# A change to a kernel

A Trainium2 kernel in raw Bass. Each change is traced through the code before it is run; then its result is given, and at the end why.

## The inputs

From the reference program:

~~~python
kernel_name = 'mk_prb_d1_jaxref_r8_58dbd1'
_drawn_inputs = setup_inputs
def setup_inputs(seed: int=0):
    np.random.seed(seed)
    _w = jnp.asarray
    def _L0_attn_setup():
        import jax, jax.numpy as jnp
        import numpy as np
        import math
        H = 16
        EPS = 1e-05
        key = jax.random.key(seed)
        ks = jax.random.split(key, 4)
        B, T, D = (2, 256, 128)
        s = 1.0 / math.sqrt(D)
        return {'x': jax.random.normal(ks[0], (B, T, D), dtype=jnp.float32), 'ln_g': jnp.ones((D,), jnp.float32), 'ln_b': jnp.zeros((D,), jnp.float32), 'Wq': jax.random.normal(ks[1], (D, D), jnp.float32) * s, 'bq': jnp.zeros((D,), jnp.float32), 'Wk': jax.random.normal(ks[2], (D, D), jnp.float32) * s, 'bk': jnp.zeros((D,), jnp.float32), 'Wv': jax.random.normal(ks[3], (D, D), jnp.float32) * s, 'bv': jnp.zeros((D,), jnp.float32)}
    _L0_attn_in = _L0_attn_setup()
    def _L0_ffn_setup():
        import jax, jax.numpy as jnp
        import numpy as np
        B, S, DIM = (2, 256, 128)
        HID = 256
        E, NSH, TOPK = (8, 2, 2)
        def _ffn(x, w1, w2, w3):
            return jax.nn.silu(x @ w1.T) * (x @ w3.T) @ w2.T
        key = jax.random.key(seed)
        ks = jax.random.split(key, 8)
        sc = 0.02
        return {'x': jax.random.normal(ks[0], (B, S, DIM), jnp.float32), 'router_w': jax.random.normal(ks[1], (E, DIM), jnp.float32) * sc, 'expert_bias': jnp.zeros((E,), jnp.float32), 'w1': jax.random.normal(ks[2], (E, HID, DIM), jnp.float32) * sc, 'w3': jax.random.normal(ks[3], (E, HID, DIM), jnp.float32) * sc, 'w2': jax.random.normal(ks[4], (E, DIM, HID), jnp.float32) * sc, 'sw1': jax.random.normal(ks[5], (NSH, HID, DIM), jnp.float32) * sc, 'sw3': jax.random.normal(ks[6], (NSH, HID, DIM), jnp.float32) * sc, 'sw2': jax.random.normal(ks[7], (NSH, DIM, HID), jnp.float32) * sc}
    _L0_ffn_in = _L0_ffn_setup()
    _d = {'L0_attn_x': _L0_attn_in['x'], 'L0_attn_ln_g': _L0_attn_in['ln_g'], 'L0_attn_ln_b': _L0_attn_in['ln_b'], 'L0_attn_Wq': _L0_attn_in['Wq'], 'L0_attn_bq': _L0_attn_in['bq'], 'L0_attn_Wk': _L0_attn_in['Wk'], 'L0_attn_bk': _L0_attn_in['bk'], 'L0_attn_Wv': _L0_attn_in['Wv'], 'L0_attn_bv': _L0_attn_in['bv'], 'L0_ffn_router_w': _L0_ffn_in['router_w'], 'L0_ffn_expert_bias': _L0_ffn_in['expert_bias'], 'L0_ffn_w1': _L0_ffn_in['w1'], 'L0_ffn_w3': _L0_ffn_in['w3'], 'L0_ffn_w2': _L0_ffn_in['w2'], 'L0_ffn_sw1': _L0_ffn_in['sw1'], 'L0_ffn_sw3': _L0_ffn_in['sw3'], 'L0_ffn_sw2': _L0_ffn_in['sw2']}
    _x0 = _d['L0_attn_x']
    _d['L0_attn_x'] = jax.random.normal(jax.random.fold_in(jax.random.key(seed), 1), (16, 512, 128), dtype=_x0.dtype)
    del _x0
    return _d
def setup_inputs(seed=0):
    import zlib
    import numpy as np
    out = dict(_drawn_inputs(seed))
    spreads = {'L0_attn_ln_g': (1.0, 0.6),
     'L0_attn_ln_b': (0.0, 0.391),
     'L0_attn_bq': (0.0, 2.0),
     'L0_attn_bk': (0.0, 2.0),
     'L0_attn_bv': (0.0, 0.401),
     'L0_ffn_expert_bias': (0.0, 0.8)}
    factors = {'L0_ffn_router_w': 8.0,
     'L0_ffn_w1': 8.0,
     'L0_ffn_w3': 8.0,
     'L0_ffn_w2': 8.0,
     'L0_ffn_sw1': 4.926,
     'L0_ffn_sw3': 4.899,
     'L0_ffn_sw2': 4.91}
    for name, (base, spread) in spreads.items():
        noise = np.random.default_rng([zlib.crc32(name.encode()), seed]).standard_normal(out[name].shape)
        drawn = base * np.exp(spread * noise) if base else spread * noise
        out[name] = jnp.asarray(drawn.astype(out[name].dtype))
    for name, factor in factors.items():
        out[name] = (out[name] * factor).astype(out[name].dtype)
    return out
~~~

## The kernel

This version passes the check below. Parts that the changes do not touch are left out, as marked.

~~~python
from contextlib import ExitStack
import concourse.bass as bass
from concourse import mybir
from concourse.bass import OrderedEngineSet
F32 = mybir.dt.float32
F32R = mybir.dt.float32r
U32 = mybir.dt.uint32
ALU = mybir.AluOpType
ACT = mybir.ActivationFunctionType
AX_X = mybir.AxisListType.X
P = 128
EPS = 1e-5
TERMS = 4
GROUP = 4
# ... lines 15 to 25 left out
def prenorm_attention_moe(nc, x, vecs, wqkv, experts, router, router_bias, rank, tile_no, tri, ident_in, out):
    B, T, D = x.shape
    E = router.shape[1]
    NE = experts.shape[1]
    HID = experts.shape[2] // 3
    NB = T // P
    TB = B * NB
    HC = HID // P
    HEADS = 16
    DH = D // HEADS
    GROUPS = HEADS // GROUP
    SCALE = float(DH) ** -0.5
    ROWS = DH * TERMS
    G_ALL = B * GROUPS
    TILES = (TOP_K * B * T + E * (T - 1)) // T
    SPARE = TILES - TOP_K * B
    REGION = B * T + T
    SLOTS = E * REGION + SPARE * T
    assert D == P and ROWS * GROUP == P and T == 512 and B % 2 == 0 and GROUPS == 4 and NB == 4
    assert tile_no.shape[0] >= TILES >= B
    def scratch(name, shape):
        return nc.dram_tensor(name, shape, F32, kind="Internal").ap()
# ... lines 48 to 50 left out
    with ExitStack() as outer:
        def keep(name, shape, dt):
            return outer.enter_context(nc.sbuf_tensor(name, shape, dt))
        ident = keep("ident", [P, P], F32)
# ... lines 55 to 63 left out
        before = keep("before", [P, P], F32)
# ... lines 65 to 73 left out
def attention_block(nc, env):
    vecs, wqkv, out = (env[k] for k in ("vecs", "wqkv", "out"))
    B, T, D, NB, DH, HEADS, GROUPS, ROWS, G_ALL, SCALE = (
        env[k] for k in ("B", "T", "D", "NB", "DH", "HEADS", "GROUPS", "ROWS", "G_ALL", "SCALE"))
    routed_dram, base_dram, ident, ones, xn_all, r2_all, picks, slots = (
        env[k] for k in ("routed_dram", "base_dram", "ident", "ones", "xn", "r2", "picks", "slots"))
    UNITS = GROUP * NB
    STEPS = UNITS // 2
    SLOTS_S = 4
    HALF = T // 2
    PV_LAG = 3
    PAIR_ROWS = DH + 1
    with ExitStack() as ctx:
        def sb(name, shape, dt):
            return ctx.enter_context(nc.sbuf_tensor(name, shape, dt))
        def sem(name):
            return ctx.enter_context(nc.semaphore(name))
        vec = sb("vec", [P, 5], F32)
        bq_scaled = sb("bq_scaled", [P, 1], F32)
        wp_raw = sb("wp_raw", [P, 3, D], F32)
        wp_hi = sb("wp_hi", [P, 3, D], F32R)
        wp_lo = sb("wp_lo", [P, 3, D], F32R)
        xa = sb("xa", [P, NB, D], F32)
        slot = sb("slot_tile", [P, TOP_K, NB], U32)
        pick = sb("pick_tile", [P, TOP_K, NB], F32)
        routed = sb("routed", [P, TOP_K, NB, D], F32)
        base = sb("base", [P, 2, NB, D], F32)
        total = sb("total", [P, 2, NB, D], F32)
        xaT = sb("xaT", [P, T], F32)
        xaT_hi = sb("xaT_hi", [P, T], F32R)
        xaT_lo = sb("xaT_lo", [P, T], F32R)
        qT = sb("qT", [P, T], F32)
        kT = sb("kT", [P, T], F32)
        vT = sb("vT", [P, T], F32)
        q_terms = sb("q_terms", [P, 2, TERMS, T], F32R)
        k_terms = sb("k_terms", [P, 2, TERMS, T], F32R)
# ... lines 110 to 117 stand in the diff
        fence = sb("fence", [P, 1], F32)
        attn = sb("attn", [P, 2, NB, D], F32)
        ps_s = ctx.enter_context(nc.psum_tensor("ps_s", [P, SLOTS_S, T], F32))
        ps_t = ctx.enter_context(nc.psum_tensor("ps_t", [P, BANKS, T], F32))
        ps_out = ctx.enter_context(nc.psum_tensor("ps_out", [P, T], F32))
        params_loaded = sem("params_loaded")
        consts_ready = sem("consts_ready")
        terms_set = sem("terms_set")
        xa_ready = sem("xa_ready")
        picked = sem("picked")
        gathered = [sem("gathered0"), sem("gathered1")]
        base_loaded = [sem("base_loaded0"), sem("base_loaded1")]
        total_step = sem("total_step")
        total_stored = [sem("total_stored0"), sem("total_stored1")]
        xa_hi_ready = sem("xa_hi_ready")
        xa_lo_ready = sem("xa_lo_ready")
        hi_terms = sem("hi_terms")
        lo_terms = sem("lo_terms")
        stacks_loaded = [sem(f"stacks_loaded{g}") for g in range(GROUPS)]
        shift_loaded = sem("shift_loaded")
        s_filled = sem("s_filled")
        s_freed = sem("s_freed")
        t_filled = sem("t_filled")
        t_freed = sem("t_freed")
        pv_done = sem("pv_done")
        oT_ready = sem("oT_ready")
        recip_ready = sem("recip_ready")
        PARAM_DMAS = 2
        TOTAL = TOP_K + 3
        block = ctx.enter_context(nc.Block())
        EXTRA = {(0, 6): "vt", (1, 4): "xa", (2, 4): "q", (3, 0): "k", (3, 4): "v"}
# ... lines 149 to 156 stand in the diff
        def at_start(b, g=0):
            return fixed(b) and b == 0 and g == 0
        def at_end(b, g=3):
            return fixed(b) and b == B - 1 and g == GROUPS - 1
        def prepares(b):
            return not fixed(b) or b < B - 2
        def has_next(b):
            return not fixed(b) or b < B - 1
        def ahead(b, g):
            return not fixed(b) or b * GROUPS + g + 2 < G_ALL
        def extra_at(b, g, s):
            kind = EXTRA.get((g, s))
            if kind == "vt":
                return kind if has_next(b) else None
            return kind if kind and prepares(b) else None
        def t_base(b):
            if fixed(b) and b == B - 1:
                return LEAD_T + (B - 2) * PER_T + GROUPS * UNITS + 1
            return b * PER_T + LEAD_T
        def t_off(b, g, k):
            extras = sum(1 for at in EXTRA if at < (g, k // 2) and extra_at(b, *at))
            return g * UNITS + k + extras
        def t_bank(b, off):
            return ((t_base(b) if fixed(b) else 0) + off) % BANKS
        def prep_unit(kind, n):
            if fixed(n) and n < 2 and (kind, n) != ("vt", 1):
                at = n * len(LEAD_KINDS) + LEAD_KINDS.index(kind)
                return at, at % BANKS
            b = n - 1 if kind == "vt" else n - 2
            (g, s), = [at for at, name in EXTRA.items() if name == kind]
            off = t_off(b, g, 2 * s + 1) + 1
            return t_base(b) + off, t_bank(b, off)
        def s_slots(b):
            uses = []
            for g in range(GROUPS):
# ... lines 192 to 199 stand in the diff
        def s_use(b, par, kind, g, k=0):
            off = s_slots(b).index((kind, g, k))
            if fixed(b):
# ... lines 203 to 208 stand in the diff
        def other_pair(k):
            return (k + 2) % GROUP
        def batches(eng, body):
            body(0, 0)
            body(1, 1)
            with hinted_loop(nc, eng, 1, B // 2 - 1) as pair:
                body(pair * 2, 0)
                body(pair * 2 + 1, 1)
            body(B - 2, 0)
            body(B - 1, 1)
        def half(b, par):
            return b // 2 if fixed(b) else (b - par) // 2
        @block.sync
        def _(sp):
            sp.dma_start(vec[:, :], vecs).then_inc(params_loaded, 16)
            sp.dma_start(wp_raw[:, :, :], wqkv).then_inc(params_loaded, 16)
            def load_base(n, par):
                if not (fixed(n) and n < 2):
                    sp.wait_ge(total_step, (n - 1) * TOTAL)
                src = base_dram[n] if fixed(n) else base_dram[bass.ds(n, 1)].rearrange("o p n d -> (o p) n d")
                sp.dma_start(base[:, par], src).then_inc(base_loaded[par], 16)
            def store_total(n, par):
                sp.wait_ge(total_step, n * TOTAL + TOTAL)
                dst = out[n] if fixed(n) else out[bass.ds(n, 1)].rearrange("o t d -> (o t) d")
                sp.dma_start(dst.rearrange("(n p) d -> p n d", p=P), total[:, par]).then_inc(total_stored[par], 16)
            def load_stacks(n, par, g):
                sp.wait_ge(lo_terms, n * 2 + 2)
                rows = GROUP * DH
                for stack, terms in ((k_stack, k_terms), (q_stack, q_terms)):
                    sp.dma_start(stack[:, g, :].bitcast(F32),
                                 terms[g * rows:(g + 1) * rows, par].bitcast(F32)).then_inc(stacks_loaded[g], 16)
            def load_shift(g, par, freed):
# ... lines 241 to 257 stand in the diff
                        store_total(b - 1, 1 - par)
                    if has_next(b):
                        sp.wait_ge(t_filled, t_base(b) + (t_off(b, g, UNITS - 1) + 1))
                        load_stacks(b + 1, 1 - par, g)
            batches(sp, body)
            store_total(B - 1, (B - 1) % 2)
            for stored in total_stored:
                sp.wait_ge(stored, 8 * B)
        @block.gpsimd
        def _(pool):
            def wide(v):
                return v.rearrange("p (n o) -> p n o", o=1).broadcast_to([P, NB, D])
            def scale_xn(n):
                if not (fixed(n) and n == 0):
                    pool.wait_ge(t_filled, prep_unit("xa", n - 1)[0] + 1)
                pool.tensor_tensor(xa[:, :, :], xn_all[:, bass.ds(n * NB, NB), :],
                                   wide(r2_all[:, bass.ds(n * NB, NB)]), ALU.mult).then_inc(xa_ready, 1)
            def take_picks(n):
                for k in range(TOP_K):
                    pool.tensor_copy(slot[:, k, :], slots[k][:, bass.ds(n * NB, NB)]).then_inc(picked, 1)
                    pool.tensor_copy(pick[:, k, :], picks[k][:, bass.ds(n * NB, NB)]).then_inc(picked, 1)
            def gather(n):
                pool.wait_ge(picked, n * (2 * TOP_K) + 2 * TOP_K)
                pool.tensor_tensor(fence[:, :], fence[:, :], fence[:, :], ALU.mult)
                for k in range(TOP_K):
                    for t in range(NB):
                        pool.indirect_dma_start(routed[:, k, t, :], None, routed_dram,
                                                bass.IndirectOffsetOnAxis(ap=slot[:, k, t:t + 1], axis=0)
                                                ).then_inc(gathered[k], 16)
            def add_up(n, par):
                step = n * TOTAL
                for k in range(TOP_K):
                    pool.wait_ge(gathered[k], n * (16 * NB) + 16 * NB)
                    pool.tensor_tensor(routed[:, k], routed[:, k], wide(pick[:, k, :]), ALU.mult).then_inc(total_step, 1)
                pool.wait_ge(base_loaded[par], (half(n, par) + 1) * 16)
                if not (fixed(n) and n < 2):
# ... lines 294 to 298 left out
                pool.wait_ge(s_freed, out_use(n + 1, 1 - par, 0)[0] + 1)
                pool.wait_ge(total_step, step + (TOP_K + 2))
                pool.tensor_tensor(total[:, par], total[:, par], attn[:, par], ALU.add).then_inc(total_step, 1)
            def split_xa(n):
                if not (fixed(n) and n == 0):
                    pool.wait_ge(t_freed, prep_unit("xa", n)[0] + 1)
                    pool.wait_ge(t_filled, prep_unit("v", n - 1)[0] + 1)
                    pool.tensor_tensor(xaT_hi[:, :], xaT[:, :], ones[:, 0:1].broadcast_to([P, T]),
                                       ALU.mult).then_inc(xa_hi_ready, 1)
# ... lines 308 to 310 left out
            def split_q(n, par):
                if not (fixed(n) and n == 0):
                    pool.wait_ge(t_freed, prep_unit("q", n)[0] + 1)
                    pool.tensor_tensor(q_terms[:, par, HI_SLOTS_Q[0]:HI_SLOTS_Q[1] + 1, :],
                                       qT[:, :].rearrange("p (o t) -> p o t", o=1).broadcast_to([P, 2, T]),
                                       ones[:, 0:1].rearrange("p (o t) -> p o t", o=1).broadcast_to([P, 2, T]),
                                       ALU.mult).then_inc(hi_terms, 1)
# ... lines 318 to 320 left out
            def split_k(n, par):
                if not (fixed(n) and n == 0):
                    pool.wait_ge(t_freed, prep_unit("k", n)[0] + 1)
                    pool.tensor_tensor(k_terms[:, par, HI_SLOTS_K[0]:HI_SLOTS_K[1] + 1:2, :],
                                       kT[:, :].rearrange("p (o t) -> p o t", o=1).broadcast_to([P, 2, T]),
                                       ones[:, 0:1].rearrange("p (o t) -> p o t", o=1).broadcast_to([P, 2, T]),
                                       ALU.mult).then_inc(hi_terms, 1)
# ... lines 328 to 341 left out
            def body(b, par):
                if not at_start(b):
# ... lines 344 to 346 left out
                if not at_start(b):
# ... lines 348 to 352 left out
                    split_k(b + 2, par)
            batches(pool, body)
            take_picks(B - 1)
            gather(B - 1)
            add_up(B - 1, (B - 1) % 2)
        @block.tensor
        def _(pe):
            def t_free(unit):
                if not (fixed(unit) and unit < BANKS):
                    pe.wait_ge(t_freed, unit - (BANKS - 1))
            def s_free(use):
                if not (fixed(use) and use < SLOTS_S):
                    pe.wait_ge(s_freed, use - (SLOTS_S - 1))
            def turn_blocks(dst, src):
                for t in range(NB):
                    last = pe.transpose(dst[:, t * P:(t + 1) * P], src[:, t, :], ident[:, :])
                return last
            def prep(kind, n):
                unit, at = prep_unit(kind, n)
                if kind == "xa":
                    pe.wait_ge(xa_ready, n + 1)
                    t_free(unit)
                    turn_blocks(ps_t[:, at, :], xa).then_inc(t_filled, 1)
                elif kind == "vt":
                    pe.wait_ge(t_freed, prep_unit("v", n)[0] + 1)
                    t_free(unit)
                    turn_blocks(ps_t[:, at, :], vT[:, :].rearrange("p (n q) -> p n q", q=P)).then_inc(t_filled, 1)
                else:
                    w = "qkv".index(kind)
                    pe.wait_ge(xa_lo_ready, n + 1)
                    t_free(unit)
                    pe.matmul(ps_t[:, at, :], wp_hi[:, w, :], xaT_hi[:, :], start=True, stop=False)
                    pe.matmul(ps_t[:, at, :], wp_hi[:, w, :], xaT_lo[:, :], start=False, stop=False)
                    pe.matmul(ps_t[:, at, :], wp_lo[:, w, :], xaT_hi[:, :], start=False, stop=True).then_inc(t_filled, 1)
            def scores(use, at, g, k):
                n, j = k // GROUP, other_pair(k)
                s_free(use)
                rows = slice(j * ROWS, (j + 1) * ROWS)
                pe.matmul(ps_s[:, at, :], q_stack[rows, g, n * P:(n + 1) * P], k_stack[rows, g, :],
                          start=True, stop=True, tile_position=(j * ROWS, 0)).then_inc(s_filled, 1)
            def scores_turned(b, g, k):
                m, j = k // GROUP, k % GROUP
                off = t_off(b, g, k)
                t_free(t_base(b) + off)
                rows = slice(j * ROWS, (j + 1) * ROWS)
                pe.matmul(ps_t[:, t_bank(b, off), :], k_stack[rows, g, m * P:(m + 1) * P], q_stack[rows, g, :],
                          start=True, stop=True, tile_position=(j * ROWS, 0)).then_inc(t_filled, 1)
            def values(b, g, par, m, h):
                pe.wait_ge(t_freed, t_base(b) + (t_off(b, g, m * GROUP + GROUP - 1) + 1))
                even = g % 2 == 0
                if even and m == 0 and h == 0 and not at_start(b, g):
                    pe.wait_ge(oT_ready, b * 2 + g // 2)
                c0 = PAIR_ROWS if even else 0
                cols = slice(h * HALF, (h + 1) * HALF)
                for j in range(GROUP):
                    mm = pe.matmul(ps_out[j * ROWS:j * ROWS + 2 * PAIR_ROWS, cols],
                                   v_one[:, par, m, g * GROUP + j, c0:c0 + 2 * PAIR_ROWS],
# ... lines 410 to 418 stand in the diff
                turn_blocks(ps_s[:, at, :], oT[:, :].rearrange("p (n q) -> p n q", q=P)).then_inc(s_filled, 1)
            prep("xa", 0)
            pe.wait_ge(params_loaded, 16 * PARAM_DMAS)
            pe.wait_ge(consts_ready, 3)
            for kind in ("q", "k", "v", "vt"):
                prep(kind, 0)
            use = 0
            for G in range(2):
                pe.wait_ge(stacks_loaded[G], 32)
# ... lines 428 to 436 stand in the diff
            def body(b, par):
                for g in range(GROUPS):
                    G = b * GROUPS + g
                    g2 = (g + 2) % GROUPS
                    pe.wait_ge(shift_loaded, G * (16 * GROUP) + 16 * GROUP)
                    if ahead(b, g):
                        pe.wait_ge(stacks_loaded[g2], (b + (1 + (g + 2) // GROUPS)) * 32)
                    for s in range(STEPS):
                        scores_turned(b, g, 2 * s)
                        scores_turned(b, g, 2 * s + 1)
                        if ahead(b, g):
                            for k in (2 * s, 2 * s + 1):
                                scores(*s_use(b, par, "unit", g, k), g2, k)
                        m, h = divmod(s - PV_LAG, 2)
                        if m >= 0:
                            values(b, g, par, m, h)
                        elif g > 0:
# ... lines 454 to 462 stand in the diff
                        if kind:
                            prep(kind, b + (1 if kind == "vt" else 2))
            batches(pe, body)
            for s in range(PV_LAG):
                m, h = divmod(s - PV_LAG, 2)
                values(B - 1, GROUPS - 1, (B - 1) % 2, m + NB, h)
            turn_output(*out_use(B, 0, 0), B * 2)
        @block.scalar
        def _(act):
            act.wait_ge(params_loaded, 16 * PARAM_DMAS)
            def empty(kind, n):
                unit, at = prep_unit(kind, n)
                act.wait_ge(t_filled, unit + 1)
                first = fixed(n) and n == 0
                if kind == "xa":
                    if not first:
                        act.wait_ge(xa_lo_ready, n)
                    op = act.activation(xaT[:, :], ps_t[:, at, :], ACT.Identity, bias=vec[:, 1:2], scale=vec[:, 0:1])
                elif kind == "q":
                    if not first:
                        act.wait_ge(lo_terms, n * 2 - 1)
                    op = act.activation(qT[:, :], ps_t[:, at, :], ACT.Identity, bias=bq_scaled[:, :], scale=SCALE)
                elif kind == "k":
                    if not first:
                        act.wait_ge(lo_terms, n * 2)
                    op = act.activation(kT[:, :], ps_t[:, at, :], ACT.Identity, bias=vec[:, 3:4])
                else:
                    op = act.activation(vT[:, :], ps_t[:, at, :], ACT.Identity, bias=vec[:, 4:5])
                op.then_inc(t_freed, 1)
            def place_values(n, par):
                unit, at = prep_unit("vt", n)
                act.wait_ge(t_filled, unit + 1)
                act.activation(v_one[:, par, :, :, PAIR_ROWS:PAIR_ROWS + DH],
                               ps_t[:, at, :].rearrange("p (n h d) -> p n h d", n=NB, d=DH),
                               ACT.Copy).then_inc(t_freed, 1)
            def read_output(b, g):
                act.wait_ge(pv_done, b * (2 * UNITS) + (g + 2) * (2 * NB))
# ... lines 500 to 509 left out
            def body(b, par):
                for g in range(GROUPS):
                    for k in range(UNITS):
                        m, j = k // GROUP, k % GROUP
                        off = t_off(b, g, k)
                        act.wait_ge(t_filled, t_base(b) + (off + 1))
                        if j == 0 and not at_start(b, g):
                            act.wait_ge(pv_done, b * (2 * UNITS) + 2 * ((g - 1) * NB + m + 1))
                        act.activation(probs[:, m, j, :], ps_t[:, t_bank(b, off), :], ACT.Exp).then_inc(t_freed, 1)
                        if k == 5 and g == 2:
                            read_output(b, 0)
                        if k == 5 and g == 0 and not at_start(b):
                            read_output(b - 1, 2)
                        kind = extra_at(b, g, k // 2) if k % 2 else None
                        if kind == "vt":
                            place_values(b + 1, 1 - par)
                        elif kind:
                            empty(kind, b + 2)
            batches(act, body)
            read_output(B - 1, 2)
        @block.vector
        def _(dve):
            dve.memset(ps_out[:, :], 0.0).then_inc(consts_ready, 1)
            dve.wait_ge(params_loaded, 16 * PARAM_DMAS)
            dve.tensor_copy(wp_hi[:, :, :], wp_raw[:, :, :]).then_inc(consts_ready, 1)
            dve.wait_ge(consts_ready, 2)
            dve.tensor_scalar(bq_scaled[:, :], vec[:, 2:3], SCALE, None, ALU.mult)
            dve.tensor_tensor(wp_lo[:, :, :], wp_raw[:, :, :], wp_hi[:, :, :].bitcast(F32),
                              ALU.subtract).then_inc(consts_ready, 1)
            dve.wait_ge(t_freed, prep_unit("xa", 0)[0] + 1)
            dve.tensor_copy(xaT_hi[:, :], xaT[:, :]).then_inc(xa_hi_ready, 1)
            dve.memset(v_one[:, :, :, :, 0:PAIR_ROWS], 0.0)
            dve.memset(v_one[:, :, :, :, 2 * PAIR_ROWS:3 * PAIR_ROWS], 0.0)
            dve.memset(v_one[:, :, :, :, 2 * PAIR_ROWS - 1:2 * PAIR_ROWS], 1.0)
            dve.wait_ge(t_freed, prep_unit("q", 0)[0] + 1)
            dve.tensor_copy(q_terms[:, 0, HI_SLOTS_Q[0]:HI_SLOTS_Q[1] + 1, :],
                            qT[:, :].rearrange("p (o t) -> p o t", o=1).broadcast_to([P, 2, T])).then_inc(hi_terms, 1)
            dve.wait_ge(t_freed, prep_unit("k", 0)[0] + 1)
            dve.tensor_copy(k_terms[:, 0, HI_SLOTS_K[0]:HI_SLOTS_K[1] + 1:2, :],
                            kT[:, :].rearrange("p (o t) -> p o t", o=1).broadcast_to([P, 2, T])).then_inc(hi_terms, 1)
# ... lines 550 to 561 stand in the diff
                dve.reciprocal(recip[:, :, :, :], o[:, :, :, DH:2 * PAIR_ROWS:PAIR_ROWS]).then_inc(recip_ready, 1)
                if not (fixed(n) and n < 2):
                    dve.wait_ge(total_step, (n - 1) * TOTAL)
                dve.wait_ge(recip_ready, n * 2 + (g // 2 + 1))
                for i in range(2):
                    dst = attn[:, par, :, (g + i) * GROUP * DH:(g + i + 1) * GROUP * DH].rearrange(
                        "p n (j d) -> p n j d", d=DH)
                    rb = recip[:, :, :, i:i + 1].broadcast_to([P, NB, GROUP, DH])
                    op = dve.tensor_tensor(dst, o[:, :, :, i * PAIR_ROWS:i * PAIR_ROWS + DH], rb, ALU.mult)
                op.then_inc(s_freed, 1)
            use = 0
            for G in range(2):
# ... lines 574 to 589 stand in the diff
                            finish_output(*s_use(b, par, "out", g), b - 1, 2, 1 - par)
            batches(dve, body)
            dve.wait_ge(s_freed, LAST_OUT)
            finish_output(*out_use(B, 0, 0), B - 1, 2, (B - 1) % 2)
def route_block(nc, env):
    x, router, router_bias, rank, tile_no, tri, ident_in = (
        env[k] for k in ("x", "router", "router_bias", "rank", "tile_no", "tri", "ident_in"))
    B, T, D, NB, TB, E, TILES = (env[k] for k in ("B", "T", "D", "NB", "TB", "E", "TILES"))
    slots_dram, ident, xn, r2, logits_all, rank8, numbers, before, ones, zeros, SPARE, SLOTS = (
        env[k] for k in ("slots_dram", "ident", "xn", "r2", "logits", "rank8", "numbers", "before", "ones", "zeros",
                         "SPARE", "SLOTS"))
    experts, shared_w, NE, HID, xnT = (env[k] for k in ("experts", "shared_w", "NE", "HID", "xnT"))
    CHUNK = 4
    CHUNKS = B // CHUNK
    CB = CHUNK * NB
    ROW = P // CHUNK
    with ExitStack() as ctx:
        def sb(name, shape, dt=F32):
            return ctx.enter_context(nc.sbuf_tensor(name, shape, dt))
        def sem(name):
            return ctx.enter_context(nc.semaphore(name))
        w_router = sb("w_router", [P, E])
        bias8 = sb("bias8", [P, E])
        minus_half = sb("minus_half", [P, CB])
        bn = sb("bn", [P, 2, NB, 6])
        moments = sb("moments", [P, TB, 2])
        coef = sb("coef", [P, 6, TB])
        shared_raw = sb("shared_raw", [P, NE - E, 3 * HID])
        logitsT = sb("logitsT", [P, T])
        ps_turn = ctx.enter_context(nc.psum_tensor("ps_turn", [P, 2, T], F32))
        ps_logitsT = ctx.enter_context(nc.psum_tensor("ps_logitsT", [P, T], F32))
        ps_logits = ctx.enter_context(nc.psum_tensor("ps_logits", [P, T], F32))
        params = sem("r_params")
        x_loaded = [sem(f"r_x_loaded{n}") for n in range(B)]
        consts = sem("r_consts")
        cleared = sem("r_cleared")
# ... lines 626 to 642 left out
        def _(sp):
            for n in range(B):
                sp.dma_start(xn[:, n * NB:(n + 1) * NB, :],
                             x[n].rearrange("(n p) d -> p n d", p=P)).then_inc(x_loaded[n], 16)
                if n == 1:
                    sp.dma_start(ident[:, :], ident_in).then_inc(params, 16)
# ... lines 649 to 676 left out
        def _(pe):
# ... lines 678 to 685 left out
            def turn_logits(c):
# ... lines 687 to 689 left out
                for t in range(NB):
                    mm = pe.transpose(ps_logits[:, t * P:(t + 1) * P], logitsT[:, t * P:(t + 1) * P], ident[:, :])
# ... lines 692 to 694 left out
            for n in range(B):
# ... lines 696 to 699 left out
                for t in range(NB):
                    mm = pe.transpose(ps_turn[:, n % 2, t * P:(t + 1) * P], xn[:, n * NB + t, :], ident[:, :])
# ... lines 702 to 728 left out
        def _(dve):
# ... lines 730 to 748 left out
            def coefficients(c):
# ... lines 750 to 752 left out
                dve.scalar_tensor_tensor(out=bias, in0=mean, scalar=-1.0, in1=r,
                                         op0=ALU.mult, op1=ALU.mult).then_inc(coef_step, 1)
                dve.wait_ge(coef_step, done + 3)
                dve.tensor_tensor(vr, var, r, ALU.mult).then_inc(coef_step, 1)
                dve.wait_ge(coef_step, done + 4)
                dve.tensor_tensor(vrr, vr, r, ALU.mult).then_inc(coef_step, 1)
                dve.wait_ge(coef_step, done + 5)
                dve.tensor_scalar(ve2, vrr, EPS, None, ALU.add).then_inc(coef_step, 1)
            def normalise(n):
                dve.wait_ge(coef_step, n // CHUNK * COEF + 3)
                for t in range(n * NB, n * NB + NB // 2):
                    dve.tensor_scalar(xn[:, t, :], xn[:, t, :], coef[:, 1, t:t + 1], coef[:, 2, t:t + 1],
                                      ALU.mult, ALU.add).then_inc(normed[0], 1)
# ... lines 766 to 796 left out
def shared_block(nc, env):
    B, T, D, NB, TB, E, TILES, REGION = (env[k] for k in ("B", "T", "D", "NB", "TB", "E", "TILES", "REGION"))
# ... lines 799 to 808 left out
    UNITS = 2 * env["HC"]
    FIRST_UNIT = 2
    PICK_UNITS = (CHUNKS - 1) * PARTS
    ALONE = -(-(FIRST_UNIT + PICK_UNITS + 9) // (2 * UNITS)) * 2
    TABLE = CHUNKS * STEPS
    with ExitStack() as ctx:
        def sb(name, shape, dt=F32):
            return ctx.enter_context(nc.sbuf_tensor(name, shape, dt))
        def sem(name):
            return ctx.enter_context(nc.semaphore(name))
# ... lines 819 to 847 left out
        def begin_vector(dve):
            dve.tensor_scalar(region[:, :], rank8[:, :], float(-REGION), float(E * REGION),
                              ALU.mult, ALU.add).then_inc(region_ready, 1)
        def pick(dve, c, part):
# ... lines 852 to 856 left out
            if part == 0:
                if c:
                    dve.wait_ge(step, at)
                dve.tensor_reduce(a1, lg, AX_X, ALU.max).then_inc(step, 1)
# ... lines 861 to 863 left out
                dve.tensor_tensor(y1, q1, rank, ALU.mult).then_inc(step, 1)
            elif part == 1:
                dve.wait_ge(step, at + 3)
                dve.tensor_reduce(b1, y1, AX_X, ALU.max).then_inc(step, 1)
# ... lines 868 to 870 left out
                dve.scalar_tensor_tensor(out=rs, in0=s1, scalar=FAR_BELOW, in1=lg,
                                         op0=ALU.mult, op1=ALU.add).then_inc(step, 1)
            elif part == 2:
                dve.wait_ge(step, at + 6)
                dve.tensor_reduce(a2, rs, AX_X, ALU.max).then_inc(step, 1)
# ... lines 876 to 878 left out
                dve.tensor_tensor(y2, q2, rank, ALU.mult).then_inc(step, 1)
            elif part == 3:
                dve.wait_ge(step, at + 9)
                dve.tensor_reduce(b2, y2, AX_X, ALU.max).then_inc(step, 1)
# ... lines 883 to 886 left out
            elif part == 4:
                dve.wait_ge(step, at + BOTH)
                for e in range(E):
                    start = upto[:, c * CB - 1, e:e + 1] if c else 0.0
                    dve.tensor_tensor_scan(up[:, :, e], ones[:, 0:CB], bo[:, :, e], start,
                                           ALU.mult, ALU.add).then_inc(step, 1)
                dve.wait_ge(step, at + (BOTH + E))
                dve.tensor_tensor(ea, up, bo, ALU.subtract).then_inc(step, 1)
            elif part == 7:
# ... lines 896 to 900 left out
                dve.tensor_tensor(o1, pl, s1, ALU.mult).then_inc(step, 1)
                dve.tensor_tensor(o2, pl, s2, ALU.mult).then_inc(step, 1)
                dve.wait_ge(step, at + (COUNTED + 3))
                dve.tensor_reduce(chunk_of(slot_no1, c), o1, AX_X, ALU.add).then_inc(step, 1)
                dve.tensor_reduce(chunk_of(slot_no2, c), o2, AX_X, ALU.add).then_inc(step, 1)
# ... lines 906 to 908 left out
        def table(dve, part):
            at = TABLE
            if part == 0:
                dve.wait_ge(placed, CHUNKS + 1)
                dve.tensor_scalar(count[:, :], totals, 1.0 / T, None, ALU.mult).then_inc(step, 1)
# ... lines 914 to 920 left out
                dve.tensor_reduce(tiles[:, :], more_than[:, :, :], AX_X, ALU.add).then_inc(step, 1)
            elif part == 1:
                dve.wait_ge(step, at + 4)
                dve.tensor_tensor_scan(tiles_upto[:, :], ones[:, 0:E], tiles[:, :], 0.0,
                                       ALU.mult, ALU.add).then_inc(step, 1)
                dve.tensor_scalar(slots_over[:, :], tiles[:, :], float(-T), float(REGION),
                                  ALU.mult, ALU.add).then_inc(step, 1)
# ... lines 928 to 930 left out
            elif part == 2:
                dve.wait_ge(step, at + 7)
                dve.tensor_reduce(expert_no[:, :], past[:, :, :], AX_X, ALU.add).then_inc(step, 1)
                dve.tensor_tensor(past_slots[:, :, :], past[:, :, :], by_expert(slots_over[:, :], TILES),
                                  ALU.mult).then_inc(step, 1)
                dve.wait_ge(step, at + 9)
                dve.tensor_reduce(shift_of[:, :], past_slots[:, :, :], AX_X, ALU.add).then_inc(step, 1)
            elif part == 3:
                dve.wait_ge(step, at + 10)
                dve.tensor_scalar(tile_expert[:, :], expert_no[:, :], float(E - 1), None, ALU.min).then_inc(step, 1)
                dve.scalar_tensor_tensor(out=tile_slot[:, :], in0=numbers[:, :], scalar=float(T), in1=shift_of[:, :],
                                         op0=ALU.mult, op1=ALU.add).then_inc(step, 1)
                dve.tensor_tensor(diff[:, :], m2[:, :], m1[:, :], ALU.subtract).then_inc(step, 1)
        def rows_of_outputs(dve, part):
            at = TABLE + 13
            if part == 0:
                dve.wait_ge(step, at)
                dve.scalar_tensor_tensor(out=moved_by[:, :], in0=tiles_upto[:, :], scalar=float(T), in1=slots_over[:, :],
                                         op0=ALU.mult, op1=ALU.add).then_inc(step, 1)
                dve.wait_ge(step, at + 1)
                dve.tensor_tensor(moved_by[:, :], moved_by[:, :], region[:, :], ALU.subtract).then_inc(step, 1)
            elif part == 1:
                dve.wait_ge(step, at + 2)
                dve.tensor_tensor(slot1[:, :, :], sel1[:, :, :], by_expert(moved_by[:, :], TB), ALU.mult).then_inc(step, 1)
                dve.tensor_tensor(slot2[:, :, :], sel2[:, :, :], by_expert(moved_by[:, :], TB), ALU.mult).then_inc(step, 1)
            elif part == 2:
                for k, products in enumerate((slot1, slot2)):
                    dve.wait_ge(step, at + 3 + k)
                    dve.tensor_reduce(moved[k][:, :], products[:, :, :], AX_X, ALU.add).then_inc(step, 1)
# ... lines 960 to 964 left out
        def while_vector(dve, n, u):
            if not isinstance(n, int):
                return
            unit = n * UNITS + u
            if unit == -1:
                for part in range(PARTS - 1):
                    pick(dve, 0, part)
            if unit == 1:
                pick(dve, 0, PARTS - 1)
            unit -= FIRST_UNIT
            if 0 <= unit < PICK_UNITS:
                pick(dve, 1 + unit // PARTS, unit % PARTS)
            part = unit - PICK_UNITS - 1
# ... lines 978 to 987 left out
        def while_tensor(pe, n, u):
            if not isinstance(n, int) or n < 0:
                return
            unit = n * UNITS + u
            if unit == 1:
                count_before(pe, 0)
            unit -= FIRST_UNIT
            if 0 <= unit < PICK_UNITS and unit % PARTS == 6:
                count_before(pe, 1 + unit // PARTS)
            if unit == PICK_UNITS:
                pe.wait_ge(step, TABLE)
                pe.matmul(totals, ones[:, :], upto[:, TB - 1, :], start=True, stop=True).then_inc(placed, 1)
        def while_sync(sp, n):
            if isinstance(n, int) and n in (ALONE - 2, ALONE - 1):
                sp.wait_ge(step, TABLE + 2)
                half = E // 2
                for e in range((n - ALONE + 2) * half, (n - ALONE + 3) * half):
                    row = sp.value_load(first_free[0:1, e:e + 1], min_val=0, max_val=E * REGION - T)
                    sp.dma_start(slots_dram[bass.ds(row, T)].rearrange("(p n) d -> p n d", p=P),
# ... lines 1007 to 1020 left out
        def end_vector(dve):
# ... lines 1022 to 1026 left out
            dve.tensor_tensor(picks[1][:, :], e_diff[:, :], picks[0][:, :], ALU.mult).then_inc(weight_step, 1)
# ... lines 1028 to 1039 left out
    slots_dram, routed_dram, T, tile_slot, SLOTS = (
        env[k] for k in ("slots_dram", "routed_dram", "T", "tile_slot", "SLOTS"))
# ... lines 1042 to 1047 left out
def feed_forward(nc, env, name, rounds, per_round, tokens, result, residual=None, meanwhile=None, by_tile=False,
                 lead=None, turned=False):
    T, D, NB, E, HID, HC = (env[k] for k in ("T", "D", "NB", "E", "HID", "HC"))
    experts, ident, tile_expert = (env[k] for k in ("experts", "ident", "tile_expert"))
# ... lines 1052 to 1059 left out
    with ExitStack() as ctx:
        def sb(label, shape, dt):
            return ctx.enter_context(nc.sbuf_tensor(f"{name}_{label}", shape, dt))
        def sem(label):
            return ctx.enter_context(nc.semaphore(f"{name}_{label}"))
        def ps(label, shape):
            return ctx.enter_context(nc.psum_tensor(f"{name}_{label}", shape, F32))
# ... lines 1067 to 1174 left out
        def _(pe):
            def turn_in(n, q):
# ... lines 1177 to 1179 left out
                for t in range(NB):
                    mm = pe.transpose(ps_in[:, t * P:(t + 1) * P], xt[:, q % 2, t, :], ident[:, :])
                mm.then_inc(x_turned, 1)
            def turn_out(n):
# ... lines 1184 to 1186 left out
                for t in range(NB):
                    mm = pe.transpose(ps_out[:, t * P:(t + 1) * P], yT[:, t * P:(t + 1) * P], ident[:, :])
# ... lines 1189 to 1278 left out
        def _(dve):
# ... lines 1280 to 1283 left out
            def multiply(n, q, u):
# ... lines 1285 to 1290 left out
                dve.tensor_tensor(prod[:, r, :], ps_h3[:, u % 2, :], gate[:, r, :], ALU.mult).then_inc(prod_ready, 1)
# ... lines 1292 to 1325 left out
def kernel(**inputs):
# ... lines 1327 to 1331 left out
    D = x.shape[2]
# ... lines 1333 to 1353 left out
    for name, v in laid.items():
        v = np.ascontiguousarray(v)
        arrays[f"{name}_dram"] = v
        args.append(nc.dram_tensor(f"{name}_dram", v.shape, mybir.dt.from_np(v.dtype), kind="ExternalInput").ap())
    args.append(nc.dram_tensor("out_dram", x.shape, F32, kind="ExternalOutput").ap())
# ... lines 1359 to 1361 left out
~~~

## The check

Each version is built for the chip and then run in the instruction-level simulator with its race detector on. The run must end, and the outputs must be finite and agree with the reference within bounds. A version can fail by a data race, a semaphore race, a deadlock, NaN or inf, wrong values, a read of memory that it has not written, or a refusal by the build. The simulator fills memory that was never written with NaN and refuses most reads of bytes that still belong to an earlier tile.

## Change 1, to the kernel above

~~~diff
--- before.py
+++ after.py
@@ -110,8 +110,7 @@
         q_stack = sb("q_stack", [P, GROUPS, T], F32R)
         k_stack = sb("k_stack", [P, GROUPS, T], F32R)
         v_one = sb("v_one", [P, 2, NB, HEADS, 3 * PAIR_ROWS], F32)
-        maxima = sb("maxima", [P, 2, UNITS], F32)
-        shift = sb("shift", [UNITS, 2, P], F32R)
+        minus_max = sb("minus_max", [P, 2, UNITS], F32R)
         probs = sb("probs", [P, NB, GROUP, T], F32)
         oT = sb("oT", [P, T], F32)
         recip = sb("recip", [P, NB, GROUP, 2], F32)
@@ -149,8 +148,8 @@
         LEAD_KINDS = ("xa", "q", "k", "v", "vt")
         LEAD_T = 2 * len(LEAD_KINDS) - 1
         PER_T = GROUPS * UNITS + len(EXTRA)
-        LEAD_S = 2 * UNITS + 1
-        PER_S = GROUPS * (UNITS + 1) + 2
+        LEAD_S = 2 * UNITS
+        PER_S = GROUPS * UNITS + 2
         assert LEAD_T % BANKS == 0 and PER_T % BANKS == 0 and 2 * PER_S % SLOTS_S == 0
         def fixed(v):
             return isinstance(v, int)
@@ -192,8 +191,6 @@
                 for k in range(UNITS):
                     if ahead(b, g):
                         uses.append(("unit", g, k))
-                    if k == 1 and not at_end(b, g):
-                        uses.append(("max", g, 0))
                     if k == 9 and g % 2 == 0 and not at_start(b, g):
                         uses.append(("out", g, 0))
             return uses
@@ -203,6 +200,12 @@
                 at = (LEAD_S if b == 0 else LEAD_S - 1 + b * PER_S) + off
                 return at, at % SLOTS_S
             return b * PER_S + (LEAD_S - 1 + off), (par * PER_S + LEAD_S - 1 + off) % SLOTS_S
+        def maxima_at(b, par, g):
+            if at_start(b, g):
+                return LEAD_S
+            if g:
+                return s_use(b, par, "unit", g - 1, UNITS - 1)[0] + 1
+            return s_use(b - 1, 1 - par, "unit", GROUPS - 1, UNITS - 1)[0] + 1
         LAST_OUT = LEAD_S - 1 + (B - 1) * PER_S + len(s_slots(B - 1))
         def out_use(b, par, g):
             return (LAST_OUT, LAST_OUT % SLOTS_S) if fixed(b) and b == B else s_use(b, par, "out", g)
@@ -241,17 +244,17 @@
                 sp.wait_ge(s_freed, freed)
                 for j in range(GROUP):
                     row = j * ROWS + SHIFT_SLOT
-                    sp.dma_start(q_stack[row:row + 1, g, :].bitcast(F32),
-                                 shift[j * NB:(j + 1) * NB, par, :].bitcast(F32)).then_inc(shift_loaded, 16)
+                    sp.dma_start(q_stack[row:row + 1, g, :].bitcast(F32).rearrange("o (n p) -> o p n", p=P),
+                                 minus_max[:, par, j * NB:(j + 1) * NB].bitcast(F32)).then_inc(shift_loaded, 16)
             load_base(0, 0)
             sp.wait_ge(terms_set, 2)
             for g in range(GROUPS):
                 load_stacks(0, 0, g)
-            load_shift(0, 0, UNITS + 3)
+            load_shift(0, 0, UNITS)
             def body(b, par):
                 for g in range(GROUPS):
                     if not at_end(b, g):
-                        load_shift((g + 1) % GROUPS, (g + 1) % 2, s_use(b, par, "max", g)[0] + 1)
+                        load_shift((g + 1) % GROUPS, (g + 1) % 2, maxima_at(b, par, g))
                     if g == 1 and has_next(b):
                         load_base(b + 1, 1 - par)
                     if g == 2 and not at_start(b):
@@ -410,9 +413,6 @@
                                    probs[:, m, j, cols], start=(even and m == 0 and h == 0), stop=(not even and m == NB - 1 and h == 1),
                                    tile_position=(0, j * ROWS))
                 mm.then_inc(pv_done, 1)
-            def turn_maxima(use, at, par, maxima_at):
-                pe.wait_ge(s_freed, maxima_at)
-                pe.transpose(ps_s[0:UNITS, at, 0:P], maxima[:, par, :], ident[:, :]).then_inc(s_filled, 1)
             def turn_output(use, at, pairs):
                 pe.wait_ge(oT_ready, pairs)
                 s_free(use)
@@ -428,9 +428,6 @@
                 for k in range(UNITS):
                     scores(use, use % SLOTS_S, G, k)
                     use += 1
-                    if (G, k) == (1, 1):
-                        turn_maxima(use, use % SLOTS_S, 0, UNITS)
-                        use += 1
                     kind = {(1, 4): "xa", (1, 9): "q", (1, 12): "k", (1, 15): "v"}.get((G, k))
                     if kind:
                         prep(kind, 1)
@@ -454,9 +451,6 @@
                             values(b, g - 1, par, m + NB, h)
                         elif not at_start(b):
                             values(b - 1, GROUPS - 1, 1 - par, m + NB, h)
-                        if s == 0 and not at_end(b, g):
-                            use, at = s_use(b, par, "max", g)
-                            turn_maxima(use, at, (g + 1) % 2, use - 2 if ahead(b, g) else use)
                         if s == 4 and g % 2 == 0 and not at_start(b, g):
                             turn_output(*s_use(b, par, "out", g), b * 2 + g // 2)
                         kind = extra_at(b, g, s)
@@ -550,12 +544,8 @@
             def take_maxima(use, at, par, k):
                 dve.wait_ge(s_filled, use + 1)
                 n, j = k // GROUP, other_pair(k)
-                dve.tensor_reduce(maxima[:, par, j * NB + n:j * NB + n + 1], ps_s[:, at, :], AX_X,
-                                  ALU.max).then_inc(s_freed, 1)
-            def make_shift(use, at, par):
-                dve.wait_ge(s_filled, use + 1)
-                dve.tensor_scalar(shift[:, par, :], ps_s[0:UNITS, at, 0:P], -1.0, None,
-                                  ALU.mult).then_inc(s_freed, 1)
+                dve.tensor_reduce(minus_max[:, par, j * NB + n:j * NB + n + 1], ps_s[:, at, :], AX_X,
+                                  ALU.max, negate=True).then_inc(s_freed, 1)
             def finish_output(use, at, n, g, par):
                 dve.wait_ge(s_filled, use + 1)
                 o = ps_s[:, at, :].rearrange("p (n j r) -> p n j r", n=NB, r=ROWS)
@@ -574,16 +564,11 @@
                 for k in range(UNITS):
                     take_maxima(use, use % SLOTS_S, G, k)
                     use += 1
-                    if (G, k) == (1, 1):
-                        make_shift(use, use % SLOTS_S, 0)
-                        use += 1
             def body(b, par):
                 for g in range(GROUPS):
                     for k in range(UNITS):
                         if ahead(b, g):
                             take_maxima(*s_use(b, par, "unit", g, k), g % 2, k)
-                        if k == 1 and not at_end(b, g):
-                            make_shift(*s_use(b, par, "max", g), (g + 1) % 2)
                         if k == 9 and g == 2:
                             finish_output(*s_use(b, par, "out", g), b, 0, par)
                         if k == 9 and g == 0 and not at_start(b):
~~~

### Trace

1. Hunks in order.
 - Buffers: `maxima` and `shift` go; `minus_max` [P, 2, 16] F32R arrives.
 - Counts: `LEAD_S` 33 to 32, `PER_S` 70 to 66.
 - `s_slots`: the `"max"` uses go.
 - `maxima_at(b, par, g)` is new and gives an `s_freed` threshold.
 - `load_shift`: its source is now `minus_max[:, par, j*NB:(j+1)*NB]`, its destination is viewed as `o p n`, and its thresholds change (`UNITS`, `maxima_at`).
 - PE: `turn_maxima` goes from the definition, the lead and the body.
 - DVE: `take_maxima` writes `minus_max` with `negate=True`; `make_shift` goes.

2. Slot counts. The lead has uses 0..31. Batch 0 omits the `out` of g=0, so it has 64 + 1 = 65 uses, from 32 to 96. Batch 1 starts at 31 + 66 = 97. Batch 2 starts at 31 + 132 = 163, after 97 + 66 - 1 = 162. The assertion `2 * PER_S % SLOTS_S` is 132 % 4 = 0. The last batch, b=15, has units only for g=0 and 1 (32) plus two outs, so it starts at 1021 and `LAST_OUT` = 31 + 990 + 34 = 1055. PE and DVE both place the `out` use after unit 9, since PE's s=4 issues scores 8 and 9 before `turn_output`. The counts agree, and no bank of `ps_s` is named differently by the two sides.

3. Is the layout right? `scores` puts query `n*P + p` on output partition p, and the reduction runs over 512 keys. `take_maxima` writes column `j*NB + n`. The DMA takes (p, n) for fixed j and writes offset `n*128 + p` of a row at `j*ROWS + SHIFT_SLOT`. That is the query's own position. Each side has 128 x 4 = 512 elements; the earlier copy also paired [1, 512] with [4, 128]. The source takes partitions from dim 0, and the destination has one partition with later steps inside its row. The access is legal by the Trainium skill's DMA page, which says a non-contiguous last dim becomes one descriptor per element: slow, 512 descriptors, far below 65,535. Whether the builder objects to such a pattern is not on the page.

4. Operand check for the reduction. VectorE reads one PSUM tensor and writes SBUF, which is legal. A maximum adds nothing up, so an F32R output loses only the rounding of one value. The same rounding was formerly made by `make_shift`. A rounded shift is common to all keys of a query, so it cancels in numerator and denominator. Every column 0..15 is written for k=0..15, as j and n cover all pairs.

5. Does the new threshold cover the maxima? Group 0's maxima are uses 0..15, and `load_shift(0, 0, UNITS)` waits 16. Group 1's are uses 16..31; `maxima_at(0, 0, 0)` returns `LEAD_S` = 32. For g=1 in batch 0 the source is group 2, whose units ran in body g=0: the last is 32 + 15 = 47, threshold 48. For batch 1, g=0, it is batch 0's g=3 last unit: offset 64, use 96, threshold 97. For the last loaded shift, b=15, g=2, it is the last unit of g=1, which exists. Each threshold also shows that PE finished reading the `SHIFT_SLOT` row in `scores`. The DMA's write over that row is therefore ordered.

6. Can DVE overwrite `minus_max` while a shift DMA reads it? Buffer 0 is written again in body g=0 for group 2. The first such `take_maxima` waits `s_filled`, incremented by a score that PE issues after `shift_loaded >= 64`. Buffer 1 is written again in body g=1, after PE's wait for 128. The buffer reuse is tied to PE's wait, so it is only as good as that wait.

7. What does the wait mean now? `load_shift` issues four DMAs, each `.then_inc(shift_loaded, 16)`. PE waits `G * (16 * GROUP) + 16 * GROUP`: 64, 128, 192. One semaphore serves all groups. The question is whether the next four DMAs can be in flight before PE has observed the current four.
 - Before the change, `load_shift` for group 1 waited `s_use(0, 0, "max", 0)[0] + 1`. That use was filled by `turn_maxima` inside PE's body g=0, after PE's `wait_ge(shift_loaded, 64)`. The chain PE wait, transpose, `make_shift`, `s_freed`, SP kept the sets apart.
 - Now SP issues group 0's set after `s_freed` 16, then enters body g=0 and issues group 1's set after `s_freed` 32. Uses 16..31 come from the lead loop, where PE waits `stacks_loaded`, never `shift_loaded`. SP's own lines between the two sets contain no wait on `shift_loaded`.

8. By number: with both sets outstanding, the final value is 128. PE's first threshold of 64 can be reached by, say, 56 increments of group 0 and 8 of group 1. The Trainium skill's DMA page states that completion is not FIFO per issuing engine, that each participating engine adds separately, and that two DMAs in flight on one semaphore let a wait pass before the earlier one has landed. PE would then read a `SHIFT_SLOT` row of `q_stack[:, 0, :]` still being written.

9. Does another wait close it later? At the end of body g SP waits `t_filled` for the last turned score of that body, which follows PE's wait for shift g. That shows shift g has landed, not shift g+1. Body g+1 then issues shift g+2 once body g's maxima are freed, while shift g+1, issued in body g, is unobserved until PE enters body g+1. For b=0: entering g=1, SP knows 64 was met; set 1 (to 128) is unobserved when set 2 (to 192) is issued. The same holds in a middle batch and up to b=15, g=2. The overlap is allowed at every group, even if a whole body's time usually separates the sets.

10. Remaining removed waits. `turn_maxima`'s wait on `s_freed` served only its own transpose. Output uses keep `oT_ready`, `s_free` and `s_filled`. No cycle appears: SP's thresholds are now earlier than before, and PE's lead does not depend on shifts.

11. Weighing. Layout, counts and buffer rotation hold. The missing order between successive `shift_loaded` sets exists on every schedule as an unordered pair of increments against PE's wait, and it is met first at threshold 64. A data race on `q_stack` is its consequence; wrong values need unlucky timing. A builder objection to the element-wise DMA or the F32R reduction remains a smaller risk. The forecast is a semaphore race on `shift_loaded`.

Verdict before the run: it fails with a semaphore race (chance of passing: 8 in 100).

### Result

The version was refused by the build.

~~~text
ValueError: Your last dimension for q_stack ap.ap=[[2048, 1], [1, 128], [128, 4]] isn't contiguous! This results in O(n) DMAs for 1 element each. Fix or silence with `dma_start(..., allow_slow_non_contiguous=True)` or `with nc.allow_non_contiguous_dma(reason=...)`, which add [1, 1] padding
  line 73, in prenorm_attention_moe: attention_block(nc, env)
  line 224, in attention_block: @block.sync
  line 253, in _: load_shift(0, 0, UNITS)
  line 247, in load_shift: sp.dma_start(q_stack[row:row + 1, g, :].bitcast(F32).rearrange("o (n p) -> o p n", p=P),
~~~

## Trying a fix

The message names the destination in `load_shift`: last dimension [128, 4] of `q_stack`, step 128, one element per descriptor. Change 1's `rearrange("o (n p) -> o p n", p=P)` caused it. `scores` puts query `n*P + p` on partition p, so the four adjacent values of a `minus_max` row belong 128 columns apart. A repair can make them neighbours on both sides. Taking query columns `n:T:NB` in `scores` puts query `4*p + n` on partition p; the plain row then receives offset `4*p + n`, in runs of four. `scores_turned` keeps every query column in place. Steps 7 to 9 hold too: sets G and G+1 share `shift_loaded`. One semaphore per buffer parity separates them, because the maxima of G+1 follow PE's wait for G-1.

~~~diff
--- before.py
+++ after.py
@@ -134,5 +134,5 @@
         lo_terms = sem("lo_terms")
         stacks_loaded = [sem(f"stacks_loaded{g}") for g in range(GROUPS)]
-        shift_loaded = sem("shift_loaded")
+        shift_loaded = [sem("shift_loaded0"), sem("shift_loaded1")]
         s_filled = sem("s_filled")
         s_freed = sem("s_freed")
@@ -245,6 +245,6 @@
                 for j in range(GROUP):
                     row = j * ROWS + SHIFT_SLOT
-                    sp.dma_start(q_stack[row:row + 1, g, :].bitcast(F32).rearrange("o (n p) -> o p n", p=P),
-                                 minus_max[:, par, j * NB:(j + 1) * NB].bitcast(F32)).then_inc(shift_loaded, 16)
+                    sp.dma_start(q_stack[row:row + 1, g, :].bitcast(F32),
+                                 minus_max[:, par, j * NB:(j + 1) * NB].bitcast(F32)).then_inc(shift_loaded[par], 16)
             load_base(0, 0)
             sp.wait_ge(terms_set, 2)
@@ -392,5 +392,5 @@
                 s_free(use)
                 rows = slice(j * ROWS, (j + 1) * ROWS)
-                pe.matmul(ps_s[:, at, :], q_stack[rows, g, n * P:(n + 1) * P], k_stack[rows, g, :],
+                pe.matmul(ps_s[:, at, :], q_stack[rows, g, n:T:NB], k_stack[rows, g, :],
                           start=True, stop=True, tile_position=(j * ROWS, 0)).then_inc(s_filled, 1)
             def scores_turned(b, g, k):
@@ -436,5 +436,5 @@
                     G = b * GROUPS + g
                     g2 = (g + 2) % GROUPS
-                    pe.wait_ge(shift_loaded, G * (16 * GROUP) + 16 * GROUP)
+                    pe.wait_ge(shift_loaded[g % 2], (b * 2 + (g // 2 + 1)) * (16 * GROUP))
                     if ahead(b, g):
                         pe.wait_ge(stacks_loaded[g2], (b + (1 + (g + 2) // GROUPS)) * 32)
~~~

Both sides of the shift copy now end in a step of 1, and each value still reaches its own query. Sets 0 and 2 share a semaphore, but set 2 is issued only after maxima whose scores follow PE's wait for set 0; the same holds for every later pair. Open risks are the stationary F32R operand with step 4, the F32R output of the negated reduction, and a use of `shift_loaded` on a left-out line. Passing is more likely than not. Chance of passing: 74 in 100.

The patched version passed the check.

The run confirms that the build accepts the row copy, the `n:T:NB` operand and the F32R reduction, and that the outputs agree; the patched version was not run on a chip. The hunks in `load_shift` and `scores` cure the refusal; the patch gives up no part of the change and adds no wait. The semaphore hunks were not tested alone. A semaphore per group, as in `stacks_loaded`, would also separate the sets. "Steps 7 to 9 hold too" is too wide: step 9's `t_filled` wait stands under `if has_next(b)`, so b=15 lacks it. Step 9 is also wrong that passing PE's wait shows shift g landed, since by step 8 the shared count can pass early.

## Why change 1 failed

In a raw Bass kernel like this one, the build refuses a DMA pattern whose last dimension is strided unless the kernel allows it explicitly; the rule and both allowances are in the message. Before the change, the transpose and `make_shift` laid each row of `shift` out along the queries, so both sides were contiguous. For the sets in flight, an increment that a wait does not count must be ordered after that wait or after the increments it counts. `turn_maxima`, in PE's body, gave that order.

On a chip. The build refuses this version, so no program exists and nothing reaches a chip.

The trace in hindsight. Step 3 reached the line, computed the offset `n*128 + p`, named the element-wise cost, and then left open whether the builder objects. It treated a legal address pattern as an acceptable one. The printed `rearrange("o (n p) -> o p n", p=P)` shows a last step of P, and `load_shift` shows no allowance around its `dma_start`. Step 11 then ranked this below a fault that can only be met after a build.

Steps 7 and 8 follow from the code and the DMA page, but the two sets on one `shift_loaded` were never run. The patched version removes that pairing: the next set of one parity waits for maxima whose scores PE issues after its wait for the earlier set.

Step 9 leans on SP's `t_filled` wait as far as b=15, where `has_next(b)` is false. In that batch, the `s_freed` threshold from `maxima_at` shows instead that PE has passed its wait for the set two before the one about to be issued. Step 9 also says that SP's wait "shows shift g has landed". With one shared semaphore it shows only that the count was met, because step 8's early increments from the next set can stand in for missing ones.

To carry over. When a change lets a DMA view do a reordering, as here in place of an on-chip transpose, write out both access patterns as step and count. Before tracing semaphores, check that each last dimension has step 1 or that the code carries the explicit allowance. A build refusal ranks ahead of any race found in the same lines.
